# A change to a kernel

A Trainium2 kernel in raw Bass. Each change is traced through the code before it is run; then its result is given, and at the end why.

## The inputs

From the reference program:

~~~python
kernel_name = 'mk_vit_tower_d1_tok_img1024_r4_64fd41'
~~~

The reference program's inputs, by name, type and shape:

~~~text
x: float32 [4, 5, 128, 128]
L0_tok_W: float32 [320, 256]
L0_tok_gamma: float32 [256]
L0_attn_ln_w: float32 [256]
L0_attn_ln_b: float32 [256]
L0_attn_W_qkv: float32 [256, 768]
L0_attn_b_qkv: float32 [768]
L0_attn_W_proj: float32 [256, 256]
L0_attn_b_proj: float32 [256]
L0_ffn_router_w: float32 [256, 8]
L0_ffn_w_in: float32 [8, 256, 256]
L0_ffn_b_in: float32 [8, 256]
L0_ffn_w_out: float32 [8, 256, 256]
L0_ffn_b_out: float32 [8, 256]
~~~

## The kernel

This version passes the check below. Parts that the changes do not touch are left out, as marked.

~~~python
from contextlib import ExitStack
import concourse.bass as bass
from concourse import mybir
F32 = mybir.dt.float32
F32R = mybir.dt.float32r
BF16 = mybir.dt.bfloat16
U32 = mybir.dt.uint32
ALU = mybir.AluOpType
ACT = mybir.ActivationFunctionType
AX = mybir.AxisListType.X
P = 128
B, N, D, H, DH, E = 4, 256, 256, 16, 16, 8
NT = N // P
NC = D // P
KF = 107
NF = 3
EPS = 1e-5
SCALE = DH ** -0.5
Q_PIECE = [0, 0, 1, 1, 0, 2]
K_PIECE = [0, 1, 0, 1, 2, 0]
SLOTS = len(Q_PIECE)
MROW = SLOTS * DH
KSC = MROW + 3
G = 4
def build(nc, xT, w_tok, w_attn, w_in, w_out, columns, row_params, b_out, out):
    with ExitStack() as ctx:
        def sb(name, shape, dt=F32):
            return ctx.enter_context(nc.sbuf_tensor(name, shape, dt))
        def sem(name):
            return ctx.enter_context(nc.semaphore(name))
        bank = [ctx.enter_context(nc.psum_tensor(f"bank{i}", [P, 512], F32)) for i in range(8)]
        ps_s, ps_t, ps_l1 = bank[0:2], bank[2:4], bank[4:6]
        ps_l2, ps_x = bank[6], bank[7]
        cols = sb("cols", [P, P + E + 2 * NC + 4 + E * NC])
        at = [0]
        def columns_of(n):
            at[0] += n
            return cols[:, at[0] - n:at[0]]
        ident, iota, lnw, lnb, bqk = (columns_of(n) for n in (P, E, NC, NC, 4))
        bin_ = columns_of(E * NC).rearrange("p (e c) -> p e c", c=NC)
        rowp = sb("rowp", [P, 3 * D])
        gam, bv, bp = (rowp[:, i * D:(i + 1) * D] for i in range(3))
        bo = sb("bo", [E, D])
        nhalf = sb("nhalf", [P, NT])
        wt_hi, wt_lo = sb("wt_hi", [KF, NF, D], F32R), sb("wt_lo", [KF, NF, D], F32R)
        stage_a = sb("stage_a", [P, NC * (4 * P + 2 * D + E)])
        wa_raw = stage_a[:].rearrange("p (c n) -> p c n", c=NC)
        qk = stage_a[:, 0:4 * N].rearrange("p (m n) -> p m n", m=4)
        qk_r = stage_a[:, 4 * N:8 * N].rearrange("p (m n) -> p m n", m=4)
        wa_hi = sb("wa_hi", [P, NC, 4 * P + D + D + P], F32R)
        wa_lo = sb("wa_lo", [P, NC, 4 * P + D + D + P], F32R)
        OV, OP, OR = 4 * P, 4 * P + D, 4 * P + 2 * D
        stage_i = sb("stage_i", [P, E * NC * D])
        wi_raw = stage_i[:].rearrange("p (e c n) -> p e c n", e=E, c=NC)
        probs = stage_i[:].rearrange("p (h t n) -> p h t n", h=2 * G, t=NT)
        wi_hi = sb("wi_hi", [P, E, NC, D], F32R)
# ... lines 57 to 63 left out
        def part(a):
            used[0] += a * D
            return stage_o[:, used[0] - a * D:used[0]].rearrange("p (a n) -> p a n", a=a)
# ... lines 67 to 77 left out
        h0 = sb("h0", [P, NT, D])
        z = sb("z", [P, NT, D])
        zn = sb("zn", [P, NT, D])
        x2 = zn
        resid = [sb(f"resid{i}", [P, NT, D]) for i in range(2)]
        znT = sb("znT", [P, NC, N])
        znT_hi, znT_lo = sb("znT_hi", [P, NC, N], F32R), sb("znT_lo", [P, NC, N], F32R)
        piece = [sb(f"piece{i}", [P, 4, N], BF16) for i in range(3)]
        q_st = sb("q_st", [P, H, N], BF16)
        k_st = sb("k_st", [P, H, N], BF16)
        v_aug = sb("v_aug", [P, NT, H, 2 * DH])
        neg_max = sb("neg_max", [P, NT, H])
        m_row = sb("m_row", [H // 2, 3, N], BF16)
        m_rem = sb("m_rem", [H // 2, N])
        o_rs = sb("o_rs", [P, NT, H])
        oT_hi, oT_lo = sb("oT_hi", [P, NC, N], F32R), sb("oT_lo", [P, NC, N], F32R)
        x2T_hi, x2T_lo = ([sb(f"x2T_{n}{i}", [P, NC, N], F32R) for i in range(2)] for n in ("hi", "lo"))
        lg_max = sb("lg_max", [P, NT])
        ex = sb("ex", [P, NT, E])
        ex_sum = sb("ex_sum", [P, NT])
        ex_rs = sb("ex_rs", [P, NT])
        pr = sb("pr", [P, NT, E])
        top_p = sb("top_p", [P, NT, 8])
        top_i = sb("top_i", [P, NT, 8], U32)
        top_f = sb("top_f", [P, NT, 8])
        gate_a, gate_b = sb("gate_a", [P, NT, E]), sb("gate_b", [P, NT, E])
        gate = [sb(f"gate{i}", [P, NT, E]) for i in range(2)]
        g_hi, g_lo = ([sb(f"g_{n}{i}", [P, NC, N], F32R) for i in range(2)] for n in ("hi", "lo"))
        d_x = sem("d_x")
        d_wt, d_wa, d_wi, d_wo, d_out = sem("d_wt"), sem("d_wa"), sem("d_wi"), sem("d_wo"), sem("d_out")
        d_cols, d_rowp, d_bo = sem("d_cols"), sem("d_rowp"), sem("d_bo")
        d_stack = sem("d_stack")
        d_m = [sem(f"d_m{i}") for i in range(2)]
        dve_own, s_xlo, s_wt, s_wa = sem("dve_own"), sem("s_xlo"), sem("s_wt"), sem("s_wa")
        s_mv, s_zn, s_vaug, s_max, s_mrow, s_h1 = sem("s_mv"), sem("s_zn"), sem("s_vaug"), sem("s_max"), sem("s_mrow"), sem("s_h1")
        s_resid, s_on, s_otlo, s_x2, s_x2lo = sem("s_resid"), sem("s_on"), sem("s_otlo"), sem("s_x2"), sem("s_x2lo")
        s_lgmax, s_gate, s_gateT, s_accini, s_acc = sem("s_lgmax"), sem("s_gate"), sem("s_gateT"), sem("s_accini"), sem("s_acc")
        s_ones, s_wahi, s_wihi, s_wohi = sem("s_ones"), sem("s_wahi"), sem("s_wihi"), sem("s_wohi")
        s_tok, s_znTp, s_qkp, s_vp = sem("s_tok"), sem("s_znTp"), sem("s_qkp"), sem("s_vp")
        s_S, s_mT, s_ST, s_pv = sem("s_S"), sem("s_mT"), sem("s_ST"), sem("s_pv")
        s_oTp, s_onTp, s_proj, s_x2Tp = sem("s_oTp"), sem("s_onTp"), sem("s_proj"), sem("s_x2Tp")
        s_lgTp, s_lgp, s_gTp, s_bo = sem("s_lgTp"), sem("s_lgp"), sem("s_gTp"), sem("s_bo")
        s_l1, s_l2 = sem("s_l1"), sem("s_l2")
        s_znT, s_p0, s_qkf, s_exp = sem("s_znT"), sem("s_p0"), sem("s_qkf"), sem("s_exp")
        s_oT, s_othi, s_x2hi, s_lgT, s_ex = sem("s_oT"), sem("s_othi"), sem("s_x2hi"), sem("s_lgT"), sem("s_ex")
        s_gelu, s_ghi, s_weighted = sem("s_gelu"), sem("s_ghi"), sem("s_weighted")
        pool_own, s_rstd, s_znhi, s_znlo, s_wilo, s_wolo, s_nhalf, s_glo = (
            sem("pool_own"), sem("s_rstd"), sem("s_znhi"), sem("s_znlo"), sem("s_wilo"), sem("s_wolo"),
            sem("s_nhalf"), sem("s_glo"))
        s_rem, s_p1, s_p2 = ([sem(f"s_{n}{i}") for i in range(2)] for n in ("rem", "p1_", "p2_"))
        STACKED = 16 * 2 * SLOTS
        out_v = out.rearrange("b (t p) d -> b p t d", p=P)
        def half(bk, i):
            return bk[:, i * N:(i + 1) * N]
        def both(bk):
            return bk[:, :].rearrange("p (t n) -> p t n", n=N)
        def two(i):
            return slice(2 * i, 2 * i + 2)
        def ps_tok(b):
            return ps_l2 if b == 1 else ps_x
        def ps_qk(b, i):
            return {(0, 1): ps_l1[0], (1, 0): ps_l1[0], (1, 1): ps_l1[1]}.get((b, i), ps_x)
        def ps_v(b):
            return {0: ps_l1[1], 1: ps_l2}.get(b, ps_x)
        def ps_expert(b, e):
            return ps_x if b == B - 1 and e % 2 else ps_l2
        block = ctx.enter_context(nc.Block())
        @block.sync
        def _(sp):
            def load_x(b):
                if b >= 1:
                    sp.wait_ge(s_xlo, b)
                sp.dma_start(x_raw[:], xT[:, :, b * N:(b + 1) * N]).then_inc(d_x, 16)
            def stack(b):
                if b >= 1:
                    sp.wait_ge(s_ST, H * b)
                for i, (st, table) in enumerate(((q_st, Q_PIECE), (k_st, K_PIECE))):
                    for pc in range(3):
                        if pc == 0:
                            sp.wait_ge(s_p0, 2 * b + i + 1)
                        else:
                            sp.wait_ge((s_p1, s_p2)[pc - 1][i], b + 1)
                        for s in range(SLOTS):
                            if table[s] == pc:
                                dst = st[s * DH:(s + 1) * DH, :, :].rearrange("d (h m) n -> d h (m n)", m=2)
                                sp.dma_start(dst, piece[pc][:, two(i), :]).then_inc(d_stack, 16)
            def max_rows(b, hh):
                sp.wait_ge(s_mrow, 2 * b + hh + 1)
                for r in range(3):
                    sp.dma_start(q_st[MROW + r:MROW + r + 1, hh * 8:hh * 8 + 8, :],
                                 m_row[:, r, :]).then_inc(d_m[hh], 16)
            sp.dma_start(wt_raw, w_tok).then_inc(d_wt, 16)
            load_x(0)
            sp.dma_start(stage_a[:], w_attn).then_inc(d_wa, 16)
            sp.dma_start(stage_i[:], w_in).then_inc(d_wi, 16)
            load_x(1)
            sp.wait_ge(s_wt, 1)
            sp.dma_start(wo_raw, w_out).then_inc(d_wo, 16)
            load_x(2)
            stack(0)
            for t in range(B + 1):
                if t < B:
                    for hh in range(2):
                        max_rows(t, hh)
                if t + 3 < B:
                    load_x(t + 3)
                if t + 1 < B:
                    stack(t + 1)
                if t >= 1:
                    sp.wait_ge(s_acc, E * t)
                    sp.dma_start(out_v[t - 1], acc[(t - 1) % 2][:]).then_inc(d_out, 16)
            sp.wait_ge(d_out, 16 * B)
        @block.gpsimd
        def _(pool):
            n_own = [0]
            def link(ins):
                n_own[0] += 1
                ins.then_inc(pool_own, 1)
                pool.wait_ge(pool_own, n_own[0])
            def rsqrt(k):
                pool.wait_ge(s_mv, k + 1)
                link(pool.tensor_scalar(var_eps[:], mv[:, :, 1], EPS, None, ALU.add))
                pool.tensor_tensor(rstd[:], var_eps[:], nhalf[:], ALU.pow).then_inc(s_rstd, 1)
            def g_low(b, e):
                k = E * b + e
                pool.wait_ge(s_gelu, k + 1)
                pool.wait_ge(s_ghi, k + 1)
                if k >= 2:
                    pool.wait_ge(s_l2, k - 1)
                pool.tensor_tensor(g_lo[e % 2][:], g[e % 2][:], g_hi[e % 2][:].bitcast(F32), ALU.subtract).then_inc(s_glo, 1)
            def add_weighted(b, e):
                n_weighted[0] += 1
                pool.wait_ge(s_weighted, n_weighted[0])
                if e == 0:
                    pool.wait_ge(s_accini, b + 1)
                else:
                    pool.wait_ge(s_acc, E * b + e)
                pool.tensor_tensor(acc[b % 2][:], weighted[:], acc[b % 2][:], ALU.add).then_inc(s_acc, 1)
# ... lines 216 to 219 left out
            pool.wait_ge(s_ones, 1)
            pool.memset(k_st[MROW:KSC, :, :], 1.0).then_inc(s_ones, 1)
            pool.wait_ge(s_ones, 2)
            def wi_low(experts, last=False):
                ins = pool.tensor_tensor(wi_lo[:, experts], wi_raw[:, experts], wi_hi[:, experts].bitcast(F32), ALU.subtract)
                if last:
                    ins.then_inc(s_wilo, 1)
            def wo_low(experts, last=False):
                ins = pool.tensor_tensor(wo_lo[:, experts], wo_raw[:, experts], wo_hi[:, experts].bitcast(F32), ALU.subtract)
                if last:
                    ins.then_inc(s_wolo, 1)
# ... lines 231 to 265 left out
        def _(act):
            act.dma_start(cols[:], columns).then_inc(d_cols, 16)
            act.dma_start(rowp[:], row_params.partition_broadcast(P)).then_inc(d_rowp, 16)
            act.dma_start(bo[:], b_out).then_inc(d_bo, 16)
            def znT_out(b):
                act.wait_ge(s_znTp, b + 1)
                if b == 0:
                    act.wait_ge(d_cols, 16)
                if b >= 1:
                    act.wait_ge(s_znlo, b)
                    act.wait_ge(s_znhi, b)
                act.activation(znT[:, 0, :], half(ps_tok(b), 0), ACT.Identity, bias=lnb[:, 0:1], scale=lnw[:, 0:1])
                act.activation(znT[:, 1, :], half(ps_tok(b), 1), ACT.Identity, bias=lnb[:, 1:2],
                               scale=lnw[:, 1:2]).then_inc(s_znT, 1)
            def qk_out(b, i):
                act.wait_ge(s_qkp, 2 * b + i + 1)
                if b >= 1:
                    act.wait_ge(d_stack, STACKED * b)
                    act.wait_ge(s_rem[i], b)
                for m in range(2):
                    last = act.activation(piece[0][:, 2 * i + m, :], half(ps_qk(b, i), m), ACT.Identity,
                                          bias=bqk[:, 2 * i + m:2 * i + m + 1])
                last.then_inc(s_p0, 1)
                for m in range(2):
                    last = act.activation(qk[:, 2 * i + m, :], half(ps_qk(b, i), m), ACT.Identity,
                                          bias=bqk[:, 2 * i + m:2 * i + m + 1])
                last.then_inc(s_qkf, 1)
            def exp(b, h):
                act.wait_ge(s_ST, H * b + h + 1)
                if b == 0 and h == 0:
                    act.wait_ge(s_wilo, 1)
                if H * b + h >= 2 * G:
                    act.wait_ge(s_pv, (H * b + h - 2 * G) // G + 1)
                act.activation(probs[:, h % (2 * G), :, :], both(ps_t[h % 2]), ACT.Exp, scale=SCALE).then_inc(s_exp, 1)
            def o_out(b):
                act.wait_ge(s_pv, G * (b + 1))
                if b == 0:
                    act.wait_ge(s_wolo, 1)
                if b >= 1:
                    act.wait_ge(s_onTp, b)
                for i in range(2):
                    last = act.activation(oT[:, 2 * i:2 * i + 2, :], both(ps_s[i]), ACT.Copy)
                last.then_inc(s_oT, 1)
            def oT_high(b):
                act.wait_ge(s_onTp, b + 1)
                if b >= 1:
                    act.wait_ge(s_proj, b)
                act.activation(oT_hi[:], both(ps_s[0]), ACT.Copy).then_inc(s_othi, 1)
            def x2T_high(b):
                act.wait_ge(s_x2Tp, b + 1)
                if b >= 2:
                    act.wait_ge(s_l1, E * (b - 1))
                act.activation(x2T_hi[b % 2][:], both(ps_t[0]), ACT.Copy).then_inc(s_x2hi, 1)
            def logits(b):
                act.wait_ge(s_lgTp, b + 1)
                if b >= 1:
                    act.wait_ge(s_lgp, b)
                act.activation(lgT, ps_t[1][0:E, 0:N], ACT.Copy).then_inc(s_lgT, 1)
            def logits_exp(b):
                act.wait_ge(s_lgmax, b + 1)
                for tt in range(NT):
                    last = act.activation(ex[:, tt, :], ps_t[0][:, tt * E:(tt + 1) * E], ACT.Exp, bias=lg_max[:, tt:tt + 1])
                last.then_inc(s_ex, 1)
            def gelu(b, e):
                k = E * b + e
                act.wait_ge(s_l1, k + 1)
                if k >= 2:
                    act.wait_ge(s_glo, k - 1)
                for hc in range(NC):
                    last = act.activation(g[e % 2][:, hc, :], half(ps_l1[e % 2], hc), ACT.Gelu_apprx_tanh,
                                          bias=bin_[:, e, hc:hc + 1])
                last.then_inc(s_gelu, 1)
                act.wait_ge(s_gelu, k + 1)
                if k >= 2:
                    act.wait_ge(s_l2, k - 1)
                act.activation(g_hi[e % 2][:], g[e % 2][:], ACT.Copy).then_inc(s_ghi, 1)
            def weigh(b, e):
                act.wait_ge(s_l2, E * b + e + 1)
                if e == 0:
                    act.wait_ge(s_gate, b + 1)
                if b > 0 or e > 0:
                    act.wait_ge(s_acc, E * b + e)
                for tt in range(NT):
                    last = act.activation(weighted[:, tt, :], half(ps_expert(b, e), tt), ACT.Copy,
                                          scale=gate[b % 2][:, tt, e:e + 1])
                last.then_inc(s_weighted, 1)
            act.wait_ge(d_wa, 16)
            act.activation(wa_hi[:, :, 0:OR + E], wa_raw, ACT.Copy).then_inc(s_wahi, 1)
            act.wait_ge(d_wi, 16)
            act.activation(wi_hi[:], wi_raw, ACT.Copy).then_inc(s_wihi, 1)
            znT_out(0)
            act.wait_ge(d_wo, 16)
            act.activation(wo_hi[:], wo_raw, ACT.Copy).then_inc(s_wohi, 1)
            qk_out(0, 0)
            qk_out(0, 1)
            for t in range(B + 1):
                now, front, moe = t < B, 1 <= t < B - 1, t >= 1
                if t == 0:
                    znT_out(1)
                    qk_out(1, 0)
                if moe:
                    gelu(t - 1, 0)
                if t >= 2:
                    weigh(t - 2, 7)
                if moe:
                    gelu(t - 1, 1)
                    weigh(t - 1, 0)
                    gelu(t - 1, 2)
                    weigh(t - 1, 1)
                    gelu(t - 1, 3)
                if now:
                    for h in range(H):
                        exp(t, h)
                        if t == 0 and h == 5:
                            qk_out(1, 1)
                if now:
                    o_out(t)
                if moe:
                    gelu(t - 1, 4)
                if front:
                    znT_out(t + 1)
                if now:
                    oT_high(t)
                if moe:
                    gelu(t - 1, 5)
                if front:
                    qk_out(t + 1, 0)
                if moe:
                    gelu(t - 1, 6)
                if front:
                    qk_out(t + 1, 1)
                if now:
                    x2T_high(t)
# ... lines 399 to 404 left out
        def _(dve):
            n_own = [0]
            def link(ins):
                n_own[0] += 1
                ins.then_inc(dve_own, 1)
                dve.wait_ge(dve_own, n_own[0])
            def moments(src, k, meanwhile=None):
                for tt in range(NT):
                    ins = dve.bn_stats(stats[:, tt, :], src[:, tt, :])
                link(ins)
                if k >= 1:
                    dve.wait_ge(s_rstd, k)
                for tt in range(NT):
                    ins = dve.bn_aggr(mv[:, tt, :], stats[:, tt, :])
                ins.then_inc(s_mv, 1)
                if meanwhile:
                    meanwhile()
                dve.wait_ge(s_rstd, k + 1)
            def normed(dst, src):
                for tt in range(NT):
                    ins = dve.tensor_scalar(dst[:, tt, :], src[:, tt, :], mv[:, tt, 0:1], rstd[:, tt:tt + 1],
                                            ALU.subtract, ALU.mult)
                return ins
            def split_x(b):
                dve.wait_ge(d_x, 16 * (b + 1))
                if b >= 1:
                    dve.wait_ge(s_tok, b)
                link(dve.tensor_copy(x_hi[:], x_raw[:]))
                dve.tensor_tensor(x_lo[:], x_raw[:], x_hi[:].bitcast(F32), ALU.subtract).then_inc(s_xlo, 1)
            def wa_low(cols_, chunk):
                dve.wait_ge(s_wahi, 1)
                dve.tensor_tensor(wa_lo[:, chunk, cols_], wa_raw[:, chunk, cols_], wa_hi[:, chunk, cols_].bitcast(F32),
                                  ALU.subtract).then_inc(s_wa, 1)
            def first_norm(b, meanwhile=None):
                dve.wait_ge(s_tok, b + 1)
                tok = both(ps_tok(b))
                moments(tok, ln_index(b, 0), meanwhile)
                link(normed(z, tok))
                if b == 0:
                    dve.wait_ge(d_rowp, 16)
                for tt in range(NT):
                    ins = dve.tensor_tensor(h0[:, tt, :], z[:, tt, :], gam, ALU.mult)
                link(ins)
            def later_norms(b, meanwhile=(None, None)):
                moments(h0, ln_index(b, 1), meanwhile[0])
                link(normed(z, h0))
                moments(z, ln_index(b, 2), meanwhile[1])
                if b >= 1:
                    dve.wait_ge(s_znTp, b)
                if b >= 2:
                    dve.wait_ge(s_x2Tp, b - 1)
                normed(zn, z).then_inc(s_zn, 1)
            def residual(b):
                dve.wait_ge(s_zn, b + 1)
                link(dve.tensor_tensor(z[:], z[:], h0[:], ALU.add))
                for tt in range(NT):
                    ins = dve.tensor_tensor(resid[b % 2][:, tt, :], z[:, tt, :], bp, ALU.add)
                ins.then_inc(s_resid, 1)
                dve.wait_ge(s_resid, b + 1)
            def zn_split(b):
                dve.wait_ge(s_znT, b + 1)
                if b >= 1:
                    dve.wait_ge(s_vp, b)
                dve.tensor_copy(znT_hi[:], znT[:]).then_inc(s_znhi, 1)
                dve.wait_ge(s_znhi, b + 1)
                dve.tensor_tensor(znT_lo[:], znT[:], znT_hi[:].bitcast(F32), ALU.subtract).then_inc(s_znlo, 1)
            def pieces(b, i):
                dve.wait_ge(s_p0, 2 * b + i + 1)
# ... lines 473 to 475 left out
                dve.tensor_tensor(qk_r[:, two(i), :], qk[:, two(i), :], piece[0][:, two(i), :],
                                  ALU.subtract).then_inc(s_rem[i], 1)
                dve.wait_ge(s_rem[i], b + 1)
                if b >= 1:
# ... lines 480 to 482 left out
                dve.tensor_tensor(piece[2][:, two(i), :], qk_r[:, two(i), :], piece[1][:, two(i), :],
                                  ALU.subtract).then_inc(s_p2[i], 1)
            def v_out(b):
                dve.wait_ge(s_vp, b + 1)
                if b == 0:
                    dve.wait_ge(s_ones, 2)
                    dve.wait_ge(d_rowp, 16)
                if b >= 1:
                    dve.wait_ge(s_pv, G * b)
                for tt in range(NT):
                    ins = dve.tensor_tensor(v_aug[:, tt, :, 0:DH],
                                            half(ps_v(b), tt).rearrange("p (h d) -> p h d", d=DH),
                                            bv.rearrange("p (h d) -> p h d", d=DH), ALU.add)
                ins.then_inc(s_vaug, 1)
            def head_max(b, h):
                dve.wait_ge(s_S, H * b + h + 1)
                if h == 0 and b >= 1:
                    dve.wait_ge(s_mT, 2 * b)
                dve.tensor_reduce(neg_max[:, :, h], both(ps_s[h % 2]), AX, ALU.max, negate=True).then_inc(s_max, 1)
            def max_pieces(b, hh):
                k = 2 * b + hh
                dve.wait_ge(s_mT, k + 1)
                if k >= 1:
                    dve.wait_ge(d_m[(k - 1) % 2], 48 * ((k - 1) // 2 + 1))
                src = ps_x[0:H // 2, 0:N]
                link(dve.tensor_copy(m_row[:, 0, :], src))
                link(dve.tensor_tensor(m_rem[:], src, m_row[:, 0, :], ALU.subtract))
                link(dve.tensor_copy(m_row[:, 1, :], m_rem[:]))
                dve.tensor_tensor(m_row[:, 2, :], m_rem[:], m_row[:, 1, :], ALU.subtract).then_inc(s_mrow, 1)
            def add_expert(b, e):
                k = E * b + e
                dve.wait_ge(s_l2, k + 1)
                a = acc[b % 2]
                if e == 0:
                    dve.wait_ge(s_accini, b + 1)
                else:
                    dve.wait_ge(s_acc, k)
                for tt in range(NT):
                    ins = dve.scalar_tensor_tensor(out=a[:, tt, :], in0=half(ps_expert(b, e), tt), scalar=gate[b % 2][:, tt, e:e + 1],
                                                   in1=a[:, tt, :], op0=ALU.mult, op1=ALU.add)
                ins.then_inc(s_acc, 1)
            def normalise(b):
                dve.wait_ge(s_oTp, b + 1)
                heads = [ps_t[tt][:, :].rearrange("p (h d) -> p h d", d=2 * DH) for tt in range(NT)]
                for tt in range(NT):
                    ins = dve.reciprocal(o_rs[:, tt, :], heads[tt][:, :, DH])
                link(ins)
                for tt in range(NT):
                    ins = dve.tensor_tensor(o_n[:, tt, :].rearrange("p (h d) -> p h d", d=DH), heads[tt][:, :, 0:DH],
                                            o_rs[:, tt, :].unsqueeze(2).to_broadcast([P, H, DH]), ALU.mult)
                ins.then_inc(s_on, 1)
            def oT_low(b):
                dve.wait_ge(s_othi, b + 1)
                dve.tensor_tensor(oT_lo[:], both(ps_s[0]), oT_hi[:].bitcast(F32), ALU.subtract).then_inc(s_otlo, 1)
            def attn_out(b, meanwhile):
                h1 = acc[b % 2]
                dve.wait_ge(s_proj, b + 1)
                if b >= 2:
                    dve.wait_ge(d_out, 16 * (b - 1))
                dve.tensor_tensor(h1[:], both(ps_s[1]), resid[b % 2][:], ALU.add).then_inc(s_h1, 1)
                dve.wait_ge(s_h1, b + 1)
                moments(h1, ln_index(b, 3), meanwhile)
                dve.wait_ge(s_znTp, min(b + 2, B))
                if b >= 1:
                    dve.wait_ge(s_x2Tp, b)
                normed(x2, h1).then_inc(s_x2, 1)
            def x2T_low(b):
                dve.wait_ge(s_x2hi, b + 1)
                dve.tensor_tensor(x2T_lo[b % 2][:], both(ps_t[0]), x2T_hi[b % 2][:].bitcast(F32),
                                  ALU.subtract).then_inc(s_x2lo, 1)
            def logits_max(b):
                dve.wait_ge(s_lgp, b + 1)
                lg = ps_t[0][:, 0:NT * E].rearrange("p (t e) -> p t e", e=E)
                dve.tensor_reduce(lg_max[:], lg, AX, ALU.max, negate=True).then_inc(s_lgmax, 1)
            def gates(b):
                dve.wait_ge(s_ex, b + 1)
# ... lines 559 to 564 left out
                for tt in range(NT):
                    ins = dve.max_index(top_i[:, tt, :], top_p[:, tt, :], pr[:, tt, :])
                link(ins)
                link(dve.tensor_copy(top_f[:], top_i[:]))
                if b == 0:
                    dve.wait_ge(d_cols, 16)
                for tt in range(NT):
                    for i, dst in enumerate((gate_a, gate_b)):
                        ins = dve.tensor_scalar(dst[:, tt, :], iota, top_f[:, tt, i:i + 1], top_p[:, tt, i:i + 1],
                                                ALU.is_equal, ALU.mult)
                link(ins)
                dve.tensor_tensor(gate[b % 2][:], gate_a[:], gate_b[:], ALU.add).then_inc(s_gate, 1)
            def gates_transposed(b):
                dve.wait_ge(s_gTp, b + 1)
                dve.tensor_copy(gateT, ps_t[1][0:E, 0:N]).then_inc(s_gateT, 1)
            def first_acc(b):
                dve.wait_ge(s_bo, b + 1)
                dve.tensor_tensor(acc[b % 2][:], both(ps_t[0]), acc[b % 2][:], ALU.add).then_inc(s_accini, 1)
            dve.wait_ge(d_wt, 16)
            link(dve.tensor_copy(wt_hi[:], wt_raw[:]))
            dve.tensor_tensor(wt_lo[:], wt_raw[:], wt_hi[:].bitcast(F32), ALU.subtract).then_inc(s_wt, 1)
            split_x(0)
            link(dve.memset(wa_hi[:, :, OR + E:OR + P].bitcast(F32), 0.0))
            link(dve.memset(wa_lo[:, :, OR + E:OR + P].bitcast(F32), 0.0))
            first_norm(0, lambda: wa_low(slice(0, OV), slice(0, 1)))
            later_norms(0, (lambda: wa_low(slice(0, OV), slice(1, 2)), lambda: split_x(1)))
            residual(0)
            wa_low(slice(OV, OR + E), slice(0, NC))
            zn_split(0)
            first_norm(1)
            pieces(0, 0)
            pieces(0, 1)
            v_out(0)
            later_norms(1)
            for t in range(B + 1):
                now, front, moe = t < B, 1 <= t < B - 1, t >= 1
                def heads(h, t=t):
                    if t < B and (t != 1 or h >= 8):
                        head_max(t, h)
                        head_max(t, h + 1)
                heads(0)
                heads(2)
                if moe:
                    gates_transposed(t - 1)
                heads(4)
                if moe:
                    first_acc(t - 1)
                heads(6)
                heads(8)
                if now:
                    max_pieces(t, 0)
                heads(10)
                heads(12)
                if t == 0:
                    zn_split(1)
                heads(14)
                if now:
                    max_pieces(t, 1)
                if moe:
                    add_expert(t - 1, 2)
                if front:
                    first_norm(t + 1)
                    later_norms(t + 1)
                    residual(t + 1)
                if t == 0:
                    residual(1)
                    pieces(1, 0)
                    pieces(1, 1)
                if t + 2 < B:
                    split_x(t + 2)
# ... lines 635 to 646 left out
                if now:
                    attn_out(t, (lambda b=t + 1: pieces(b, 0)) if front else
                             (lambda: (head_max(1, 0), head_max(1, 1))) if t == 0 else None)
                if t == 0:
                    head_max(1, 2)
                    head_max(1, 3)
                if moe:
                    add_expert(t - 1, 5)
# ... lines 655 to 675 left out
        def _(pe):
            def product(o, pairs):
                for i, (w, x) in enumerate(pairs):
                    mm = pe.matmul(o, w, x, start=(i == 0), stop=(i == len(pairs) - 1))
                return mm
            def three(w_hi, w_lo, x_hi_, x_lo_):
                return [(w_hi, x_hi_), (w_lo, x_hi_), (w_hi, x_lo_)]
            def tok(b):
                pe.wait_ge(s_xlo, b + 1)
                if b == 0:
                    pe.wait_ge(s_wt, 1)
                if b >= 2:
                    pe.wait_ge(s_mrow, 2 * b)
                for tt in range(NT):
                    c = slice(tt * P, (tt + 1) * P)
                    mm = product(half(ps_tok(b), tt), [
                        pr for f in range(NF)
                        for pr in three(x_hi[:, f, c], x_lo[:, f, c], wt_hi[:, f, :], wt_lo[:, f, :])])
                mm.then_inc(s_tok, 1)
            def zn_transposes(b):
                pe.wait_ge(s_zn, b + 1)
                if b == 0:
                    pe.wait_ge(d_cols, 16)
                for c in range(NC):
                    for tt in range(NT):
                        mm = pe.transpose(ps_tok(b)[:, c * N + tt * P:c * N + (tt + 1) * P],
                                          zn[:, tt, c * P:(c + 1) * P], ident)
                mm.then_inc(s_znTp, 1)
            def qk_product(b, i):
# ... lines 705 to 711 left out
                elif b == 1:
                    pe.wait_ge(s_vaug, 1)
                elif b >= 2:
                    pe.wait_ge(s_qkf, 2 * b + 1)
# ... lines 716 to 721 left out
            def v_product(b):
                if b == 0:
                    pe.wait_ge(s_wa, 3)
                if b >= 2:
                    pe.wait_ge(s_qkf, 2 * b + 2)
                for tt in range(NT):
                    t_ = slice(tt * P, (tt + 1) * P)
                    mm = product(half(ps_v(b), tt), [
                        pr for c in range(NC)
                        for pr in three(znT_hi[:, c, t_], znT_lo[:, c, t_], wa_hi[:, c, OV:OP], wa_lo[:, c, OV:OP])])
                mm.then_inc(s_vp, 1)
            def scores(b, h):
                if h == 0:
                    pe.wait_ge(d_stack, STACKED * (b + 1))
                    if b >= 1:
                        pe.wait_ge(s_h1, b)
                if H * b + h >= 2:
                    pe.wait_ge(s_max, H * b + h - 1)
                for tt in range(NT):
                    mm = pe.matmul(half(ps_s[h % 2], tt), q_st[0:MROW, h, tt * P:(tt + 1) * P],
                                   k_st[0:MROW, h, :], start=True, stop=True)
                mm.then_inc(s_S, 1)
            def max_transposes(b, hh):
                pe.wait_ge(s_max, H * b + 8 * hh + 8)
                if hh == 0 and b == 0:
                    pe.wait_ge(s_qkf, 1)
                elif hh == 0 and b >= 2:
                    pe.wait_ge(s_vaug, b + 1)
                else:
                    pe.wait_ge(s_mrow, 2 * b + hh)
                for tt in range(NT):
                    mm = pe.transpose(ps_x[0:H // 2, tt * P:(tt + 1) * P], neg_max[:, tt, 8 * hh:8 * hh + 8], ident)
                mm.then_inc(s_mT, 1)
            def scores_t(b, h):
                if h % 8 == 0:
                    pe.wait_ge(d_m[h // 8], 48 * (b + 1))
                if h == 0 and b == 0:
                    pe.wait_ge(s_ones, 2)
                if h == 0 and b >= 1:
                    pe.wait_ge(s_accini, b)
                if H * b + h >= 2:
                    pe.wait_ge(s_exp, H * b + h - 1)
                for tt in range(NT):
                    mm = pe.matmul(half(ps_t[h % 2], tt), k_st[0:KSC, h, tt * P:(tt + 1) * P],
                                   q_st[0:KSC, h, :], start=True, stop=True)
                mm.then_inc(s_ST, 1)
            def pv(b, gr):
                pe.wait_ge(s_exp, H * b + G * (gr + 1))
                if gr == 0:
                    pe.wait_ge(s_vaug, b + 1)
                    pe.wait_ge(s_max, H * (b + 1))
                for tt in range(NT):
                    for j in range(G):
                        h = G * gr + j
                        mm = pe.matmul(ps_s[gr // 2][32 * j:32 * j + 32, (gr % 2) * N:(gr % 2 + 1) * N],
                                       v_aug[:, tt, h, :], probs[:, h % (2 * G), tt, :],
                                       start=(tt == 0), stop=(tt == NT - 1))
                mm.then_inc(s_pv, 1)
            def o_transposes(b):
                pe.wait_ge(s_oT, b + 1)
                pe.wait_ge(s_exp, H * (b + 1))
                for tt in range(NT):
                    for gr in range(G):
                        mm = pe.transpose(ps_t[tt][:, gr * P:(gr + 1) * P], oT[:, gr, tt * P:(tt + 1) * P], ident)
                mm.then_inc(s_oTp, 1)
            def on_transposes(b):
                pe.wait_ge(s_on, b + 1)
                for c in range(NC):
                    for tt in range(NT):
                        mm = pe.transpose(ps_s[0][:, c * N + tt * P:c * N + (tt + 1) * P],
                                          o_n[:, tt, c * P:(c + 1) * P], ident)
                mm.then_inc(s_onTp, 1)
            def projection(b):
                pe.wait_ge(s_othi, b + 1)
                pe.wait_ge(s_otlo, b + 1)
                for tt in range(NT):
                    t_ = slice(tt * P, (tt + 1) * P)
                    mm = product(half(ps_s[1], tt), [
                        pr for c in range(NC)
                        for pr in three(oT_hi[:, c, t_], oT_lo[:, c, t_], wa_hi[:, c, OP:OR], wa_lo[:, c, OP:OR])])
                mm.then_inc(s_proj, 1)
            def x2_transposes(b):
                pe.wait_ge(s_x2, b + 1)
                for c in range(NC):
                    for tt in range(NT):
                        mm = pe.transpose(ps_t[0][:, c * N + tt * P:c * N + (tt + 1) * P],
                                          x2[:, tt, c * P:(c + 1) * P], ident)
                mm.then_inc(s_x2Tp, 1)
            def router(b):
                pe.wait_ge(s_x2hi, b + 1)
                pe.wait_ge(s_x2lo, b + 1)
                rt = slice(OR, OR + P)
                product(ps_t[1][:, 0:N], [
                    pr for c in range(NC)
                    for pr in three(wa_hi[:, c, rt], wa_lo[:, c, rt], x2T_hi[b % 2][:, c, :], x2T_lo[b % 2][:, c, :])
                ]).then_inc(s_lgTp, 1)
            def logits_transposes(b):
                pe.wait_ge(s_lgT, b + 1)
                for tt in range(NT):
                    mm = pe.transpose(ps_t[0][:, tt * E:(tt + 1) * E], lgT[:, tt * P:(tt + 1) * P], ident[0:E, 0:E])
                mm.then_inc(s_lgp, 1)
            def gate_transposes(b):
                pe.wait_ge(s_gate, b + 1)
                for tt in range(NT):
                    mm = pe.transpose(ps_t[1][0:E, tt * P:(tt + 1) * P], gate[b % 2][:, tt, :], ident)
                mm.then_inc(s_gTp, 1)
            def b_out_product(b):
                pe.wait_ge(s_gateT, b + 1)
                if b == 0:
                    pe.wait_ge(d_bo, 16)
                for tt in range(NT):
                    mm = pe.matmul(half(ps_t[0], tt), gateT[:, tt * P:(tt + 1) * P], bo[:], start=True, stop=True)
                mm.then_inc(s_bo, 1)
            def layer1(b, e):
                k = E * b + e
                if k == 0:
                    pe.wait_ge(s_wilo, 1)
                if k < 2:
                    pe.wait_ge(s_qkf, 3 + k)
                if k >= 2:
                    pe.wait_ge(s_gelu, k - 1)
                for hc in range(NC):
                    hs = slice(hc * P, (hc + 1) * P)
                    mm = product(half(ps_l1[e % 2], hc), [
                        pr for c in range(NC)
                        for pr in three(wi_hi[:, e, c, hs], wi_lo[:, e, c, hs],
                                        x2T_hi[b % 2][:, c, :], x2T_lo[b % 2][:, c, :])])
                mm.then_inc(s_l1, 1)
            def layer2(b, e):
                k = E * b + e
                pe.wait_ge(s_ghi, k + 1)
                if k == 0:
                    pe.wait_ge(s_wolo, 1)
                    pe.wait_ge(s_vaug, 2)
                pending = k - 2 if b == B - 1 and e >= 2 else k - 1
                if pending >= 0:
                    if pending % E in BY_POOL and not (pending // E == B - 1 and pending % E == 7):
                        pe.wait_ge(s_weighted, weighted_before(pending) + 1)
                    else:
                        pe.wait_ge(s_acc, pending + 1)
                for tt in range(NT):
                    t_ = slice(tt * P, (tt + 1) * P)
                    for i, (hc, w) in enumerate([(hc, w) for w in (wo_hi, wo_lo) for hc in range(NC)]):
                        pe.matmul(half(ps_expert(b, e), tt), g_hi[e % 2][:, hc, t_], w[:, e, hc, :], start=(i == 0), stop=False)
                    pe.wait_ge(s_glo, k + 1)
                    for hc in range(NC):
                        mm = pe.matmul(half(ps_expert(b, e), tt), g_lo[e % 2][:, hc, t_], wo_hi[:, e, hc, :],
                                       start=False, stop=(hc == NC - 1))
                mm.then_inc(s_l2, 1)
            tok(0)
            zn_transposes(0)
            tok(1)
            qk_product(0, 0)
            qk_product(0, 1)
            v_product(0)
            for t in range(B + 1):
                now, front, moe = t < B, 1 <= t < B - 1, t >= 1
                def heads(h, t=t):
                    if t < B and (t != 1 or h >= 8):
                        scores(t, h)
                        scores(t, h + 1)
                heads(0)
                if t == 0:
                    zn_transposes(1)
                if moe:
                    layer1(t - 1, 0)
                heads(2)
                if moe:
                    layer1(t - 1, 1)
                    gate_transposes(t - 1)
                heads(4)
                if moe:
                    layer2(t - 1, 0)
                    b_out_product(t - 1)
                heads(6)
                if moe:
                    layer1(t - 1, 2)
                heads(8)
                if now:
                    max_transposes(t, 0)
                heads(10)
                if moe:
                    layer2(t - 1, 1)
                heads(12)
                heads(14)
                if t == 0:
                    qk_product(1, 0)
                if moe:
                    layer1(t - 1, 3)
                if now:
                    max_transposes(t, 1)
                if now:
                    scores_t(t, 0)
# ... lines 915 to 919 left out
                if now:
                    for h in range(2, H):
                        scores_t(t, h)
                        if h % G == G - 1 and h >= 2 * G - 1:
                            pv(t, h // G - 1)
                        if t == 0 and h == 4:
                            qk_product(1, 1)
                        if t == 0 and h == 10:
                            v_product(1)
                        if moe and h in (3, 9):
                            layer1(t - 1, 4 + h // 6)
                    pv(t, G - 1)
                if moe and not now:
                    layer1(t - 1, 4)
                if moe:
                    layer2(t - 1, 3)
                if moe and not now:
                    layer1(t - 1, 5)
                if now:
# ... lines 939 to 983 left out
BY_POOL = (0, 1, 7)
def weighted_before(k):
    return sum(j % E in BY_POOL for j in range(k))
def ln_index(b, i):
    if i < 3:
        return i if b == 0 else 3 + 4 * (b - 1) + i
    return 3 + 4 * b + (3 if b + 1 < B else 0)
def kernel(x, L0_tok_W, L0_tok_gamma, L0_attn_ln_w, L0_attn_ln_b, L0_attn_W_qkv, L0_attn_b_qkv,
# ... lines 992 to 998 left out
    def chunks(a):
        padded = np.zeros((KF * NF, a.shape[1]), a.dtype)
        padded[:320] = a
        return padded.reshape(NF, KF, -1).transpose(1, 0, 2)
    def rows(a):
        return a.reshape(NC, P, -1).transpose(1, 0, 2)
# ... lines 1005 to 1007 left out
    arrays = {
# ... lines 1009 to 1014 left out
        "columns": np.concatenate([
            np.eye(P, dtype=f32), np.tile(np.arange(E, dtype=f32), (P, 1)),
# ... lines 1017 to 1023 left out
    ins, args = {}, []
    for name, a in arrays.items():
        ins[name + "_dram"] = np.ascontiguousarray(a)
        args.append(nc.dram_tensor(name + "_dram", a.shape, mybir.dt.from_np(a.dtype), kind="ExternalInput").ap())
    args.append(nc.dram_tensor("out_dram", (B, N, D), F32, kind="ExternalOutput").ap())
# ... lines 1029 to 1032 left out
~~~

## The check

Each version is built for the chip and then run in the instruction-level simulator with its race detector on. The run must end, and the outputs must be finite and agree with the reference within bounds. A version can fail by a data race, a semaphore race, a deadlock, NaN or inf, wrong values, a read of memory that it has not written, or a refusal by the build. The simulator fills memory that was never written with NaN and refuses most reads of bytes that still belong to an earlier tile.

## Change 1, to the kernel above

~~~diff
--- before.py
+++ after.py
@@ -41,6 +41,7 @@
         rowp = sb("rowp", [P, 3 * D])
         gam, bv, bp = (rowp[:, i * D:(i + 1) * D] for i in range(3))
         bo = sb("bo", [E, D])
+        ident_b = sb("ident_b", [P, P], BF16)
         nhalf = sb("nhalf", [P, NT])
         wt_hi, wt_lo = sb("wt_hi", [KF, NF, D], F32R), sb("wt_lo", [KF, NF, D], F32R)
         stage_a = sb("stage_a", [P, NC * (4 * P + 2 * D + E)])
@@ -87,8 +88,9 @@
         k_st = sb("k_st", [P, H, N], BF16)
         v_aug = sb("v_aug", [P, NT, H, 2 * DH])
         neg_max = sb("neg_max", [P, NT, H])
-        m_row = sb("m_row", [H // 2, 3, N], BF16)
-        m_rem = sb("m_rem", [H // 2, N])
+        m_piece = [sb(f"m_piece{i}", [P, NT, 3, H // 2], BF16) for i in range(2)]
+        m_rem = sb("m_rem", [P, NT, H // 2])
+        m_row = sb("m_row", [3 * H // 2, N], BF16)
         o_rs = sb("o_rs", [P, NT, H])
         oT_hi, oT_lo = sb("oT_hi", [P, NC, N], F32R), sb("oT_lo", [P, NC, N], F32R)
         x2T_hi, x2T_lo = ([sb(f"x2T_{n}{i}", [P, NC, N], F32R) for i in range(2)] for n in ("hi", "lo"))
@@ -109,7 +111,7 @@
         d_stack = sem("d_stack")
         d_m = [sem(f"d_m{i}") for i in range(2)]
         dve_own, s_xlo, s_wt, s_wa = sem("dve_own"), sem("s_xlo"), sem("s_wt"), sem("s_wa")
-        s_mv, s_zn, s_vaug, s_max, s_mrow, s_h1 = sem("s_mv"), sem("s_zn"), sem("s_vaug"), sem("s_max"), sem("s_mrow"), sem("s_h1")
+        s_mv, s_zn, s_vaug, s_max, s_mp, s_h1 = sem("s_mv"), sem("s_zn"), sem("s_vaug"), sem("s_max"), sem("s_mp"), sem("s_h1")
         s_resid, s_on, s_otlo, s_x2, s_x2lo = sem("s_resid"), sem("s_on"), sem("s_otlo"), sem("s_x2"), sem("s_x2lo")
         s_lgmax, s_gate, s_gateT, s_accini, s_acc = sem("s_lgmax"), sem("s_gate"), sem("s_gateT"), sem("s_accini"), sem("s_acc")
         s_ones, s_wahi, s_wihi, s_wohi = sem("s_ones"), sem("s_wahi"), sem("s_wihi"), sem("s_wohi")
@@ -120,6 +122,7 @@
         s_l1, s_l2 = sem("s_l1"), sem("s_l2")
         s_znT, s_p0, s_qkf, s_exp = sem("s_znT"), sem("s_p0"), sem("s_qkf"), sem("s_exp")
         s_oT, s_othi, s_x2hi, s_lgT, s_ex = sem("s_oT"), sem("s_othi"), sem("s_x2hi"), sem("s_lgT"), sem("s_ex")
+        s_mrow, s_identb = sem("s_mrow"), sem("s_identb")
         s_gelu, s_ghi, s_weighted = sem("s_gelu"), sem("s_ghi"), sem("s_weighted")
         pool_own, s_rstd, s_znhi, s_znlo, s_wilo, s_wolo, s_nhalf, s_glo = (
             sem("pool_own"), sem("s_rstd"), sem("s_znhi"), sem("s_znlo"), sem("s_wilo"), sem("s_wolo"),
@@ -163,9 +166,7 @@
                                 sp.dma_start(dst, piece[pc][:, two(i), :]).then_inc(d_stack, 16)
             def max_rows(b, hh):
                 sp.wait_ge(s_mrow, 2 * b + hh + 1)
-                for r in range(3):
-                    sp.dma_start(q_st[MROW + r:MROW + r + 1, hh * 8:hh * 8 + 8, :],
-                                 m_row[:, r, :]).then_inc(d_m[hh], 16)
+                sp.dma_start(q_st[MROW:KSC, hh * 8:hh * 8 + 8, :], m_row[:]).then_inc(d_m[hh], 16)
             sp.dma_start(wt_raw, w_tok).then_inc(d_wt, 16)
             load_x(0)
             sp.dma_start(stage_a[:], w_attn).then_inc(d_wa, 16)
@@ -290,6 +291,12 @@
                     last = act.activation(qk[:, 2 * i + m, :], half(ps_qk(b, i), m), ACT.Identity,
                                           bias=bqk[:, 2 * i + m:2 * i + m + 1])
                 last.then_inc(s_qkf, 1)
+            def max_rows_out(b, hh):
+                k = 2 * b + hh
+                act.wait_ge(s_mT, k + 1)
+                if k >= 1:
+                    act.wait_ge(d_m[(k - 1) % 2], 16 * ((k - 1) // 2 + 1))
+                act.activation(m_row[:], ps_x[0:3 * H // 2, 0:N], ACT.Copy).then_inc(s_mrow, 1)
             def exp(b, h):
                 act.wait_ge(s_ST, H * b + h + 1)
                 if b == 0 and h == 0:
@@ -353,6 +360,8 @@
             act.activation(wa_hi[:, :, 0:OR + E], wa_raw, ACT.Copy).then_inc(s_wahi, 1)
             act.wait_ge(d_wi, 16)
             act.activation(wi_hi[:], wi_raw, ACT.Copy).then_inc(s_wihi, 1)
+            act.wait_ge(d_cols, 16)
+            act.activation(ident_b[:], ident, ACT.Copy).then_inc(s_identb, 1)
             znT_out(0)
             act.wait_ge(d_wo, 16)
             act.activation(wo_hi[:], wo_raw, ACT.Copy).then_inc(s_wohi, 1)
@@ -362,7 +371,6 @@
                 now, front, moe = t < B, 1 <= t < B - 1, t >= 1
                 if t == 0:
                     znT_out(1)
-                    qk_out(1, 0)
                 if moe:
                     gelu(t - 1, 0)
                 if t >= 2:
@@ -370,9 +378,16 @@
                 if moe:
                     gelu(t - 1, 1)
                     weigh(t - 1, 0)
+                if now:
+                    max_rows_out(t, 0)
+                if moe:
                     gelu(t - 1, 2)
                     weigh(t - 1, 1)
                     gelu(t - 1, 3)
+                if t == 0:
+                    qk_out(1, 0)
+                if now:
+                    max_rows_out(t, 1)
                 if now:
                     for h in range(H):
                         exp(t, h)
@@ -496,19 +511,24 @@
                 ins.then_inc(s_vaug, 1)
             def head_max(b, h):
                 dve.wait_ge(s_S, H * b + h + 1)
-                if h == 0 and b >= 1:
-                    dve.wait_ge(s_mT, 2 * b)
                 dve.tensor_reduce(neg_max[:, :, h], both(ps_s[h % 2]), AX, ALU.max, negate=True).then_inc(s_max, 1)
-            def max_pieces(b, hh):
+            def max_piece(b, hh, i):
                 k = 2 * b + hh
-                dve.wait_ge(s_mT, k + 1)
-                if k >= 1:
-                    dve.wait_ge(d_m[(k - 1) % 2], 48 * ((k - 1) // 2 + 1))
-                src = ps_x[0:H // 2, 0:N]
-                link(dve.tensor_copy(m_row[:, 0, :], src))
-                link(dve.tensor_tensor(m_rem[:], src, m_row[:, 0, :], ALU.subtract))
-                link(dve.tensor_copy(m_row[:, 1, :], m_rem[:]))
-                dve.tensor_tensor(m_row[:, 2, :], m_rem[:], m_row[:, 1, :], ALU.subtract).then_inc(s_mrow, 1)
+                whole, pc = neg_max[:, :, 8 * hh:8 * hh + 8], m_piece[hh]
+                if i == 0:
+                    dve.wait_ge(s_max, H * b + 8 * hh + 8)
+                    if b >= 1:
+                        dve.wait_ge(s_mT, k - 1)
+                    ins = dve.tensor_copy(pc[:, :, 0, :], whole)
+                else:
+                    dve.wait_ge(s_mp, 4 * k + i)
+                if i == 1:
+                    ins = dve.tensor_tensor(m_rem[:], whole, pc[:, :, 0, :], ALU.subtract)
+                if i == 2:
+                    ins = dve.tensor_copy(pc[:, :, 1, :], m_rem[:])
+                if i == 3:
+                    ins = dve.tensor_tensor(pc[:, :, 2, :], m_rem[:], pc[:, :, 1, :], ALU.subtract)
+                ins.then_inc(s_mp, 1)
             def add_expert(b, e):
                 k = E * b + e
                 dve.wait_ge(s_l2, k + 1)
@@ -599,7 +619,9 @@
             for t in range(B + 1):
                 now, front, moe = t < B, 1 <= t < B - 1, t >= 1
                 def heads(h, t=t):
-                    if t < B and (t != 1 or h >= 8):
+                    if t == 1:
+                        h = h + 8 if h < 8 else H
+                    if t < B and h < H:
                         head_max(t, h)
                         head_max(t, h + 1)
                 heads(0)
@@ -610,16 +632,18 @@
                 if moe:
                     first_acc(t - 1)
                 heads(6)
-                heads(8)
-                if now:
-                    max_pieces(t, 0)
-                heads(10)
+                for i in range(4):
+                    if now:
+                        max_piece(t, 0, i)
+                    if t < B and t != 1:
+                        head_max(t, 8 + i)
                 heads(12)
                 if t == 0:
                     zn_split(1)
                 heads(14)
                 if now:
-                    max_pieces(t, 1)
+                    for i in range(4):
+                        max_piece(t, 1, i)
                 if moe:
                     add_expert(t - 1, 2)
                 if front:
@@ -742,7 +766,9 @@
                                    k_st[0:MROW, h, :], start=True, stop=True)
                 mm.then_inc(s_S, 1)
             def max_transposes(b, hh):
-                pe.wait_ge(s_max, H * b + 8 * hh + 8)
+                pe.wait_ge(s_mp, 4 * (2 * b + hh + 1))
+                if b + hh == 0:
+                    pe.wait_ge(s_identb, 1)
                 if hh == 0 and b == 0:
                     pe.wait_ge(s_qkf, 1)
                 elif hh == 0 and b >= 2:
@@ -750,11 +776,13 @@
                 else:
                     pe.wait_ge(s_mrow, 2 * b + hh)
                 for tt in range(NT):
-                    mm = pe.transpose(ps_x[0:H // 2, tt * P:(tt + 1) * P], neg_max[:, tt, 8 * hh:8 * hh + 8], ident)
+                    mm = pe.matmul(ps_x[0:3 * H // 2, tt * P:(tt + 1) * P],
+                                   m_piece[hh][:, tt, :, :].rearrange("p r h -> p (r h)"), ident_b[:],
+                                   start=True, stop=True)
                 mm.then_inc(s_mT, 1)
             def scores_t(b, h):
                 if h % 8 == 0:
-                    pe.wait_ge(d_m[h // 8], 48 * (b + 1))
+                    pe.wait_ge(d_m[h // 8], 16 * (b + 1))
                 if h == 0 and b == 0:
                     pe.wait_ge(s_ones, 2)
                 if h == 0 and b >= 1:
@@ -877,7 +905,9 @@
             for t in range(B + 1):
                 now, front, moe = t < B, 1 <= t < B - 1, t >= 1
                 def heads(h, t=t):
-                    if t < B and (t != 1 or h >= 8):
+                    if t == 1:
+                        h = h + 8 if h < 8 else H
+                    if t < B and h < H:
                         scores(t, h)
                         scores(t, h + 1)
                 heads(0)
~~~

### Trace

1. Hunks in order.
 - Buffers: `ident_b` [P, P] BF16 is new; `m_piece[0..1]` [P, NT, 3, 8] BF16 is new; `m_rem` becomes [P, NT, 8]; `m_row` becomes [24, N] BF16.
 - Semaphores: `s_mp` and `s_identb` are added, and `s_mrow` is declared on the later line.
 - SP `max_rows`: three DMAs become one, 16 on `d_m[hh]`.
 - ACT: new `max_rows_out` reads `ps_x[0:24, 0:N]` into `m_row`; a copy writes `ident_b`; `qk_out(1, 0)` moves between `max_rows_out(0, 0)` and `max_rows_out(0, 1)`.
 - DVE: `head_max` loses its `s_mT` wait; `max_pieces` becomes `max_piece(b, hh, i)`; `heads` is remapped at t = 1; `heads(8)` and `heads(10)` become an interleaved loop.
 - PE: `max_transposes` waits on `s_mp` and uses a BF16 matmul; `scores_t` waits for 16 * (b + 1); `heads` is remapped at t = 1.

2. Space. Per partition the old `m_row` plus `m_rem` took 1536 + 1024 = 2560 bytes. The new set takes 256 (`ident_b`) + 192 (two `m_piece`) + 64 (`m_rem`) + 512 (`m_row`) = 1024. Usage falls.

3. The DMA. Does the single transfer keep the order? The matmul output row is r * 8 + h, from `rearrange("p r h -> p (r h)")`. The destination `q_st[MROW:KSC, hh*8:hh*8+8, :]` walks r over partitions 96, 97, 98, then h, then n. The source walks 24 partitions, then n. Both cover 3 * 8 * 256 = 6144 elements in the same order. The printed `stack` DMA likewise pairs [16, 8, 512] with [128, 2, 256], so differing views of equal count are in use.

4. `d_m` counts. Each `d_m[hh]` gains 16 per b. `scores_t(b, 0)` waits for 16 * (b + 1). `max_rows_out` for k = 1 waits `d_m[0]` >= 16, for k = 2 `d_m[1]` >= 16, for k = 7 `d_m[0]` >= 16 * 4. The single `m_row` is therefore rewritten only after the previous DMA landed in full, which is what the Trainium skill (DMA: Bandwidth & Descriptors) requires: only the full 16 means all data has landed.

5. Operands. The matmul has lhsT [128, 24] BF16 and rhs `ident_b[:]` [128, 128] BF16, giving [24, 128] fp32 in `ps_x`; M = 24 and N = 128 fit one bank. `ident_b` is written by ACT after `d_cols` >= 16, and PE waits `s_identb` >= 1 at its first use. The pieces are already bf16, so multiplying by one and copying to BF16 loses nothing.

6. WAR on `neg_max`. With the `s_mT` wait gone, who still reads it? Only `max_piece` with i = 0 and 1. The i = 2 call waits `s_mp` >= 4k + 2, so both reads are complete before any `head_max` of the next b issues on the same queue. `m_piece[hh]` is rewritten only after `s_mT` >= k - 1, meaning transposes k - 2 are done. `m_rem` is rewritten at i = 1, behind `s_mp` >= 4k + 1, which covers the previous i = 3. These close.

7. RAW on `neg_max`. `max_piece(b, hh, 0)` waits `s_max` >= 16b + 8hh + 8. At b = 0, hh = 0 this is 8, met by `head_max(0, 7)`. At t = 1 it is 24, with all of 8..15 already issued; `s_max` is raised only by DVE, whose queue is strict FIFO.

8. The t = 1 remap. `heads(0, 2, 4, 6)` become heads 8..15 on both PE and DVE, and later calls map to H and do nothing. The DVE loop skips `head_max` by `t != 1`. Heads 0..7 of b = 1 come from the end of t = 0, as before. Both sides agree for t = 1.

9. Interleaving at t = 0. Does each `head_max` in the loop find its scores issued before PE needs `s_mp`? The DVE lines are `for i in range(4): if now: max_piece(t, 0, i)` followed by `head_max(t, 8 + i)`. Unrolled for t = 0:
 - `max_piece(0,0,0)`: `s_mp` = 1.
 - `head_max(0, 8)`: waits `s_S` >= 9.
 - `max_piece(0,0,1)`: `s_mp` = 2.
 - `head_max(0, 9)`: waits `s_S` >= 10.
 - `max_piece(0,0,2)`: `s_mp` = 3.
 - `head_max(0, 10)`: waits `s_S` >= 11.
 - `max_piece(0,0,3)`: `s_mp` = 4.

10. PE at t = 0. The printed loop over t, which the diff changes only inside the `heads` definition, runs `heads(8)`, then `max_transposes(t, 0)`, then `heads(10)`. After `heads(8)`, scores 0..9 are issued, so `s_S` can reach 10 and no more. `max_transposes(0, 0)` begins with `pe.wait_ge(s_mp, 4 * (2 * b + hh + 1))`, which is 4. `scores(0, 10)`, the instruction that would make `s_S` 11, sits behind that wait.

11. Joining the two. DVE stands at `head_max(0, 10)` with `s_mp` = 3 and needs `s_S` = 11. PE stands at `max_transposes(0, 0)` with `s_S` = 10 and needs `s_mp` = 4. Can anything else raise either one? `s_mp` is incremented only in `max_piece` and `s_S` only in `scores`. Both waits stand in the instruction streams of their own engines, so neither engine moves past. The old code had no such edge: `max_transposes(0, 0)` waited `s_max` >= 8, available after head 7, and DVE ran `max_pieces` before `heads(10)`.

12. ACT. At t = 0 it stops at `max_rows_out(0, 0)`, waiting `s_mT` >= 1, which PE never raises; SP stops at `s_mrow` >= 1. They are victims of the cycle, not part of it. The `qk_out(1, 0)` move is harmless here: PE issues `qk_product(1, 0)` before `max_transposes(0, 1)`, the same order as on ACT.

13. `ps_x` reuse. `max_transposes(0, 0)` waits `s_qkf` >= 1, and later ones wait `s_mrow` or `s_vaug`; `tok(b)` for b >= 2 waits `s_mrow` >= 2b, now raised by the ACT reader of that bank. No bank conflict shows in the printed lines. The left-out part of `qk_product` does not bear on the cycle.

14. Weighing. Memory accesses before the stop appear ordered and the operands legal. The cycle between `head_max(0, 10)` and `max_transposes(0, 0)` depends on no timing and is met in the first trip. The forecast is that the run never ends.

Verdict before the run: it deadlocks (chance of passing: 3 in 100).

### Result

The version deadlocked.

~~~text
DeadlockException: Deadlock detected!
simulate(): machine quiescent with 13 timeline(s) still parked — deadlock:
  Core 0: DVE waits for PE, PE waits for DVE.
  Core 0: DVE is stuck at I-1168 (TensorReduce, kernel.py:514): s_S (Sem140) is 10 and must be >= 11. PE I-1936 (Matmult, kernel.py:765) would add 1, but comes 4 instructions after I-1931, where PE is stuck; 53 more instructions would add to it.
  Core 0: PE is stuck at I-1931 (EventSemaphore, just before kernel.py:779): s_mp (Sem120) is 3 and must be >= 4. DVE I-1170 (TensorTensor, kernel.py:530) would add 1, but comes 1 instruction after I-1168, where DVE is stuck; 28 more instructions would add to it.
  Core 0: PL is stuck at I-203 (TensorScalarPtr, kernel.py:200): s_mv (Sem116) is 6 and m
~~~

## Trying a fix

Steps 9 to 11 found this: I-1168 is `head_max(0, 10)`, with `s_S` 10 where 11 is needed, and I-1931 is the `s_mp` wait of `max_transposes(0, 0)`, 3 against 4. PE must issue scores 10 and 11 first; that keeps the DVE interleaving.

~~~diff
--- before.py
+++ after.py
@@ -928,7 +928,7 @@
                     layer1(t - 1, 2)
                 heads(8)
+                heads(10)
                 if now:
                     max_transposes(t, 0)
-                heads(10)
                 if moe:
                     layer2(t - 1, 1)
~~~

`scores(t, 10)` and `scores(t, 11)` need only `head_max` 8 and 9, which precede the blocked one. `s_S` then passes 11, DVE finishes the fourth piece and `s_mp` reaches 4. At t = 2 and 3 the same order holds, and at t = 1 `heads(10)` does nothing. No count or space changes. The risk left is a later fault, such as an ordering that the removed `s_mT` waits gave left-out lines. Chance of passing: 82 in 100.

The patched version passed the check.

The run confirms that the patched order completes and passes; the patched version was not run on a chip. The patch cures the fault and keeps the DVE interleaving, but `max_transposes` now queues behind two more heads' scores. The sentence "PE must issue scores 10 and 11 first" above is too strong: score 10 alone releases `max_piece(0, 0, 3)`, and DVE could instead run that piece before `head_max(0, 10)`.

## Why change 1 failed

The rule comes from the code: each engine's stream is held at its wait while the increment that the other needs lies behind it. Before the change PE waited there for the first eight heads' `s_max`, and DVE ran `max_pieces` before `heads(10)`, so no cycle existed. The hang guide of the Trainium skill lists unsatisfiable semaphore waits as a cause of kernel hangs, so a chip would hang too (not run).

The trace in hindsight. Steps 9 to 11 decided it and hold. Step 8 leaned on left-out lines: of heads 0 to 7 for b = 1, only `head_max` 0 to 3 at the end of t = 0 are printed. The doubts over the combined DMA, the BF16 matmul, the remap at t = 1 and the dropped `s_mT` wait are closed by the patched version as far as the simulator goes, since it keeps all of them.

To carry over. When work on one engine is interleaved with steps that wait on another engine, unroll the instruction streams of the engines involved, for the first trip and for every later trip whose order differs. Then look for a cycle of waits, in which each wait needs an increment that is queued behind the next wait. An increment queued behind a wait is harmless as long as that wait can be met without it.
